# Merged high/low router weights with a summing reduce, a shared residual-bias add, per-tile norm signalling, and a rescheduled weight split

A Trainium2 kernel in raw Bass, reviewed for correctness before it was run.

## The reference

~~~python
import numpy as np
import jax
import jax.numpy as jnp
def _softmax(x, axis=-1):
    return jax.nn.softmax(x, axis=axis)
def _gelu(x):
    return jax.nn.gelu(x, approximate=True)
def _silu(x):
    return jax.nn.silu(x)
def _sigmoid(x):
    return jax.nn.sigmoid(x)
def _layernorm(x, axis=-1, eps=1e-05):
    m = jnp.mean(x, axis=axis, keepdims=True)
    v = jnp.var(x, axis=axis, keepdims=True)
    return (x - m) / jnp.sqrt(v + eps)
def _scatter_add(tgt, idx, src, axis=0):
    return tgt.at[idx].add(src)
def _segment_sum(src, seg, n):
    return jax.ops.segment_sum(src, seg, n)
kernel_name = 'mk_xattn_ffn_d1_seqx_r8_1d647a'
def setup_inputs(seed: int=0):
    np.random.seed(seed)
    _w = jnp.asarray
    def _rec_inputs():
        import jax
        import jax.numpy as jnp
        _rk = jax.random.key(seed)
        x = -0.0005207 + 1.001 * jax.random.normal(jax.random.fold_in(_rk, 1), (2, 512, 128), jnp.float32)
        _lenS = 512 - jax.random.randint(jax.random.fold_in(_rk, 7), (2,), 0, max(1, 512 // 4) + 1, jnp.int32)
        _lenS2 = 77 - jax.random.randint(jax.random.fold_in(_rk, 8), (2,), 0, max(1, 77 // 4) + 1, jnp.int32)
        _ctx_1024P = jax.random.normal(jax.random.fold_in(_rk, 11), (2, 16, 128), jnp.float32)
        _ctx_1024c = jax.random.dirichlet(jax.random.fold_in(_rk, 511), 0.3 * jnp.ones((16,), jnp.float32), (2, 77))
        _ctx_1024t = jnp.einsum('bsk,bkd->bsd', _ctx_1024c, _ctx_1024P)
        _ctx_1024t = _ctx_1024t * jax.lax.rsqrt(jnp.mean(jnp.square(_ctx_1024t)) + 1e-12) * 0.953939
        ctx_1024 = -0.000514642 + 1.00011 * (_ctx_1024t + 0.3 * jax.random.normal(jax.random.fold_in(_rk, 611), (2, 77, 128), jnp.float32))
        return (x, ctx_1024)
    x, ctx_1024 = _rec_inputs()
    def _L0_xattn_setup():
        import jax, jax.numpy as jnp
        import numpy as np
        EMBED_DIM = 128
        NUM_HEADS = 16
        HEAD_DIM = EMBED_DIM // NUM_HEADS
        WINDOW = 64
        def apply_rope(x):
            B, H, S, d = x.shape
            half = d // 2
            pos = jnp.arange(S, dtype=x.dtype)
            freqs = 1.0 / 10000.0 ** (jnp.arange(half, dtype=x.dtype) / half)
            ang = pos[:, None] * freqs[None, :]
            cos, sin = (jnp.cos(ang), jnp.sin(ang))
            x1, x2 = (x[..., :half], x[..., half:])
            return jnp.concatenate([x1 * cos - x2 * sin, x1 * sin + x2 * cos], axis=-1)
        def _forward(query, key, value, q_w, q_b, k_w, k_b, v_w, v_b, o_w, o_b):
            B, S_q, D = query.shape
            S_k = key.shape[1]
            H, d, W = (NUM_HEADS, HEAD_DIM, WINDOW)
            q = (query @ q_w.T + q_b).reshape(B, S_q, H, d).transpose(0, 2, 1, 3)
            k = (key @ k_w.T + k_b).reshape(B, S_k, H, d).transpose(0, 2, 1, 3)
            v = (value @ v_w.T + v_b).reshape(B, S_k, H, d).transpose(0, 2, 1, 3)
            q = apply_rope(q) * d ** (-0.5)
            k = apply_rope(k)
            q_pos = jnp.arange(S_q)[:, None]
            offsets = jnp.arange(-W, 1)[None, :]
            idx = q_pos + offsets
            local_mask = (idx < 0) | (idx >= S_k)
            gidx = jnp.clip(idx, 0, S_k - 1)
            k_win = k[:, :, gidx, :]
            v_win = v[:, :, gidx, :]
            scores = jnp.einsum('bhqd,bhqwd->bhqw', q, k_win)
            mask = local_mask[None, None, :, :]
            scores = jnp.where(mask, -jnp.inf, scores)
            m = jnp.max(scores, axis=-1, keepdims=True)
            m = jnp.where(jnp.isfinite(m), m, 0.0)
            e = jnp.exp(scores - m)
            denom = jnp.sum(e, axis=-1, keepdims=True)
            probs = jnp.where(denom > 0, e / jnp.where(denom > 0, denom, 1.0), 0.0)
            ctx = jnp.einsum('bhqw,bhqwd->bhqd', probs, v_win)
            ctx = ctx.transpose(0, 2, 1, 3).reshape(B, S_q, D)
            return ctx @ o_w.T + o_b
        key = jax.random.key(seed)
        ks = jax.random.split(key, 12)
        B, S, D = (1, 256, EMBED_DIM)
        scale = 1.0 / np.sqrt(D)
        inp = {'query': jax.random.normal(ks[0], (B, S, D), jnp.float32), 'key': jax.random.normal(ks[1], (B, S, D), jnp.float32), 'value': jax.random.normal(ks[2], (B, S, D), jnp.float32), 'q_w': jax.random.normal(ks[3], (D, D), jnp.float32) * scale, 'q_b': jax.random.normal(ks[4], (D,), jnp.float32) * 0.01, 'k_w': jax.random.normal(ks[5], (D, D), jnp.float32) * scale, 'k_b': jax.random.normal(ks[6], (D,), jnp.float32) * 0.01, 'v_w': jax.random.normal(ks[7], (D, D), jnp.float32) * scale, 'v_b': jax.random.normal(ks[8], (D,), jnp.float32) * 0.01, 'o_w': jax.random.normal(ks[9], (D, D), jnp.float32) * scale, 'o_b': jax.random.normal(ks[10], (D,), jnp.float32) * 0.01}
        return inp
    _L0_xattn_all = _L0_xattn_setup()
    _L0_xattn_in = {k: v for k, v in _L0_xattn_all.items() if k in ('q_w', 'q_b', 'k_w', 'k_b', 'v_w', 'v_b', 'o_w', 'o_b')}
    del _L0_xattn_all
    def _L0_ffn_setup():
        import jax, jax.numpy as jnp
        import numpy as np
        B, S, D = (1, 256, 128)
        E, K, F = (8, 2, 176)
        NS = 2
        SCALE = 2.5
        def _swiglu_mlp(x, wg, wu, wd):
            return jax.nn.silu(x @ wg) * (x @ wu) @ wd
        key = jax.random.key(seed)
        ks = jax.random.split(key, 8)
        s = 0.02
        return {'hidden_states': jax.random.normal(ks[0], (B, S, D), jnp.float32), 'gate_w': jax.random.normal(ks[1], (E, D), jnp.float32) * s, 'w_gate': jax.random.normal(ks[2], (E, D, F), jnp.float32) * s, 'w_up': jax.random.normal(ks[3], (E, D, F), jnp.float32) * s, 'w_down': jax.random.normal(ks[4], (E, F, D), jnp.float32) * s, 'sw_gate': jax.random.normal(ks[5], (D, F * NS), jnp.float32) * s, 'sw_up': jax.random.normal(ks[6], (D, F * NS), jnp.float32) * s, 'sw_down': jax.random.normal(ks[7], (F * NS, D), jnp.float32) * s}
    _L0_ffn_all = _L0_ffn_setup()
    _L0_ffn_in = {k: v for k, v in _L0_ffn_all.items() if k in ('gate_w', 'w_gate', 'w_up', 'w_down', 'sw_gate', 'sw_up', 'sw_down')}
    del _L0_ffn_all
    return {'x': x, 'ctx_1024': ctx_1024, 'L0_xattn_q_w': _L0_xattn_in['q_w'], 'L0_xattn_q_b': _L0_xattn_in['q_b'], 'L0_xattn_k_w': _L0_xattn_in['k_w'], 'L0_xattn_k_b': _L0_xattn_in['k_b'], 'L0_xattn_v_w': _L0_xattn_in['v_w'], 'L0_xattn_v_b': _L0_xattn_in['v_b'], 'L0_xattn_o_w': _L0_xattn_in['o_w'], 'L0_xattn_o_b': _L0_xattn_in['o_b'], 'L0_ffn_gate_w': _L0_ffn_in['gate_w'], 'L0_ffn_w_gate': _L0_ffn_in['w_gate'], 'L0_ffn_w_up': _L0_ffn_in['w_up'], 'L0_ffn_w_down': _L0_ffn_in['w_down'], 'L0_ffn_sw_gate': _L0_ffn_in['sw_gate'], 'L0_ffn_sw_up': _L0_ffn_in['sw_up'], 'L0_ffn_sw_down': _L0_ffn_in['sw_down']}
def reference(x, ctx_1024, L0_xattn_q_w, L0_xattn_q_b, L0_xattn_k_w, L0_xattn_k_b, L0_xattn_v_w, L0_xattn_v_b, L0_xattn_o_w, L0_xattn_o_b, L0_ffn_gate_w, L0_ffn_w_gate, L0_ffn_w_up, L0_ffn_w_down, L0_ffn_sw_gate, L0_ffn_sw_up, L0_ffn_sw_down):
    import jax
    import jax.numpy as jnp
    def _L0_xattn_ref(query, key, value, q_w, q_b, k_w, k_b, v_w, v_b, o_w, o_b):
        import jax, jax.numpy as jnp
        import numpy as np
        EMBED_DIM = 128
        NUM_HEADS = 16
        HEAD_DIM = EMBED_DIM // NUM_HEADS
        WINDOW = 64
        def apply_rope(x):
            B, H, S, d = x.shape
            half = d // 2
            pos = jnp.arange(S, dtype=x.dtype)
            freqs = 1.0 / 10000.0 ** (jnp.arange(half, dtype=x.dtype) / half)
            ang = pos[:, None] * freqs[None, :]
            cos, sin = (jnp.cos(ang), jnp.sin(ang))
            x1, x2 = (x[..., :half], x[..., half:])
            return jnp.concatenate([x1 * cos - x2 * sin, x1 * sin + x2 * cos], axis=-1)
        def _forward(query, key, value, q_w, q_b, k_w, k_b, v_w, v_b, o_w, o_b):
            B, S_q, D = query.shape
            S_k = key.shape[1]
            H, d, W = (NUM_HEADS, HEAD_DIM, WINDOW)
            q = (query @ q_w.T + q_b).reshape(B, S_q, H, d).transpose(0, 2, 1, 3)
            k = (key @ k_w.T + k_b).reshape(B, S_k, H, d).transpose(0, 2, 1, 3)
            v = (value @ v_w.T + v_b).reshape(B, S_k, H, d).transpose(0, 2, 1, 3)
            q = apply_rope(q) * d ** (-0.5)
            k = apply_rope(k)
            q_pos = jnp.arange(S_q)[:, None]
            offsets = jnp.arange(-W, 1)[None, :]
            idx = q_pos + offsets
            local_mask = (idx < 0) | (idx >= S_k)
            gidx = jnp.clip(idx, 0, S_k - 1)
            k_win = k[:, :, gidx, :]
            v_win = v[:, :, gidx, :]
            scores = jnp.einsum('bhqd,bhqwd->bhqw', q, k_win)
            mask = local_mask[None, None, :, :]
            scores = jnp.where(mask, -jnp.inf, scores)
            m = jnp.max(scores, axis=-1, keepdims=True)
            m = jnp.where(jnp.isfinite(m), m, 0.0)
            e = jnp.exp(scores - m)
            denom = jnp.sum(e, axis=-1, keepdims=True)
            probs = jnp.where(denom > 0, e / jnp.where(denom > 0, denom, 1.0), 0.0)
            ctx = jnp.einsum('bhqw,bhqwd->bhqd', probs, v_win)
            ctx = ctx.transpose(0, 2, 1, 3).reshape(B, S_q, D)
            return ctx @ o_w.T + o_b
        return _forward(query, key, value, q_w, q_b, k_w, k_b, v_w, v_b, o_w, o_b)
    def _L0_ffn_ref(hidden_states, gate_w, w_gate, w_up, w_down, sw_gate, sw_up, sw_down):
        import jax, jax.numpy as jnp
        import numpy as np
        B, S, D = (1, 256, 128)
        E, K, F = (8, 2, 176)
        NS = 2
        SCALE = 2.5
        def _swiglu_mlp(x, wg, wu, wd):
            return jax.nn.silu(x @ wg) * (x @ wu) @ wd
        identity = hidden_states
        x = hidden_states.reshape(-1, hidden_states.shape[-1])
        T = x.shape[0]
        logits = x.astype(jnp.float32) @ gate_w.astype(jnp.float32).T
        scores = jax.nn.softmax(logits, axis=-1)
        topk_w, topk_i = jax.lax.top_k(scores, K)
        topk_w = topk_w / (topk_w.sum(-1, keepdims=True) + 1e-20) * SCALE
        combine = jnp.zeros((T, E), jnp.float32).at[jnp.arange(T)[:, None], topk_i].set(topk_w)
        g = jax.nn.silu(jnp.einsum('td,edf->etf', x, w_gate)) * jnp.einsum('td,edf->etf', x, w_up)
        expert_out = jnp.einsum('etf,efd->etd', g, w_down)
        y = jnp.einsum('te,etd->td', combine, expert_out).astype(x.dtype)
        y = y.reshape(identity.shape)
        return y + _swiglu_mlp(identity, sw_gate, sw_up, sw_down)
    x = x + _L0_xattn_ref(_layernorm(x, axis=-1), ctx_1024, ctx_1024, L0_xattn_q_w, L0_xattn_q_b, L0_xattn_k_w, L0_xattn_k_b, L0_xattn_v_w, L0_xattn_v_b, L0_xattn_o_w, L0_xattn_o_b)
    x = x + _L0_ffn_ref(_layernorm(x, axis=-1), L0_ffn_gate_w, L0_ffn_w_gate, L0_ffn_w_up, L0_ffn_w_down, L0_ffn_sw_gate, L0_ffn_sw_up, L0_ffn_sw_down)
    return x
_drawn_inputs = setup_inputs
def setup_inputs(seed=0):
    import zlib
    import numpy as np
    out = dict(_drawn_inputs(seed))
    spreads = {}
    factors = {'L0_xattn_q_b': 8.0,
     'L0_xattn_k_b': 28.362,
     'L0_xattn_v_b': 8.0,
     'L0_xattn_o_b': 5.165,
     'L0_ffn_gate_w': 5.558,
     'L0_ffn_w_gate': 4.865,
     'L0_ffn_w_up': 4.818,
     'L0_ffn_w_down': 4.828,
     'L0_ffn_sw_gate': 6.106,
     'L0_ffn_sw_up': 6.088,
     'L0_ffn_sw_down': 6.086}
    for name, (base, spread) in spreads.items():
        noise = np.random.default_rng([zlib.crc32(name.encode()), seed]).standard_normal(out[name].shape)
        drawn = base * np.exp(spread * noise) if base else spread * noise
        out[name] = jnp.asarray(drawn.astype(out[name].dtype))
    for name, factor in factors.items():
        out[name] = (out[name] * factor).astype(out[name].dtype)
    return out
~~~

## The kernel before

This version passed the check below.

Parts that the change does not touch are left out, as marked.

~~~python
from contextlib import ExitStack
import numpy as np
import concourse.bass as bass
from concourse import mybir
F32 = mybir.dt.float32
F32R = mybir.dt.float32r
BF16 = mybir.dt.bfloat16
ALU = mybir.AluOpType
ACT = mybir.ActivationFunctionType
AX = mybir.AxisListType
P = 128
D = 128
NB = 2
S = 512
S_CTX = 77
WINDOW = 64
H = 16
DH = D // H
E = 8
F = 176
FS = 2 * F
HID = E * F + FS
NCH = -(-HID // P)
NEXP = E * F // P
NSH = NCH - NEXP
NARROW = FS - (NSH - 1) * P
assert NEXP * P == E * F
CW = 3 * P
GT = 4 * P
HALVES = [slice(0, GT // 2), slice(GT // 2, GT)]
LAST = 2 * NCH - 1
LN_EPS = 1e-5
TOP_SCALE = 2.5
TOP_EPS = 1e-20
MASKED = -1e30
TILES = [
# ... lines 37 to 45 left out
NT = len(TILES)
GROUPS = [[3, 4, 5, 6], [7, 0, 1, 2]]
ATT_ROWS = [128, 128, 64]
NQ = sum(ATT_ROWS)
QCOL = [0, 128, 256]
# ... lines 51 to 54 left out
STEPS = [(0, g) for g in range(4)] + [(1, g) for g in range(4)] + [(2, 0)]
# ... lines 56 to 63 left out
AW, AW_W = columns(ctxT=NB * S_CTX, kw=D, kws=D, vw=D, ctx2T=NB * R2, bias=4, gw=E, qw=D, qws=D, ow=D)
CB_W = P + S_CTX + NK2
def build(nc, x, attw, c1, c2, cbf, sel, rows, wall, out):
    with ExitStack() as ctx:
        def sb(name, shape, dt=F32):
            return ctx.enter_context(nc.sbuf_tensor(name, shape, dt))
        def sem(name):
            return ctx.enter_context(nc.semaphore(name))
        xr = sb("xr", [P, NT, D])
        attw_sb = sb("attw_sb", [P, AW_W])
        c1_sb = sb("c1_sb", [P, C1_W])
        c2_sb = sb("c2_sb", [P, C2_W])
        cb = sb("cb", [P, CB_W], BF16)
        ob = sb("ob", [P, D])
        vb = sb("vb", [P, D])
        sel_sb = sb("sel_sb", [2 * E, NEXP, P])
        sel_r = sb("sel_r", [2 * E, NEXP, P], F32R)
        w = sb("w", [P, NCH, CW])
        w_hi = sb("w_hi", [P, NCH, CW], F32R)
        w_lo = sb("w_lo", [P, NCH, CW], F32R)
        gw_hi = sb("gw_hi", [P, E], F32R)
        gw_lo = sb("gw_lo", [P, E], F32R)
        stats = sb("stats", [P, NT + 3, 6])
        mv = sb("mv", [P, NT + 3, 2])
        rstd = sb("rstd", [P, NT + 3])
        xn = sb("xn", [P, NT + 3, D])
        xn1T = sb("xn1T", [P, NQ])
        q2 = sb("q2", [P, NQ])
        qT = sb("qT", [P, NQ])
        k2 = sb("k2", [P, NB * S_CTX])
        kT = sb("kT", [P, NB * S_CTX])
# ... lines 95 to 97 left out
        vbd2 = sb("vbd2", [R2, NB, 2, H2, DH + 1])
        smax = sb("smax", [P, 8, 4])
        smax2 = sb("smax2", [64, H])
        prob = sb("prob", [P, 8, 4, S_CTX])
        prob2 = sb("prob2", [64, H, NK2])
        probT = sb("probT", [R2, 2, 4 * P])
        rden = sb("rden", [P, 3, H])
        cn = sb("cn", [P, 3, D])
        cT = sb("cT", [P, 3, P])
        lmax = sb("lmax", [P, 2, 4])
        lexp = sb("lexp", [P, 2, 4, E])
        lsum = sb("lsum", [P, 2, 4])
        lrec = sb("lrec", [P, 2, 4])
        lp = sb("lp", [P, 2, 4, E])
        ldif = sb("ldif", [P, 2, 4, E, E])
        lrank = sb("lrank", [P, 2, 4, E])
        lsel = sb("lsel", [P, 2, 4, E])
        tsum = sb("tsum", [P, 2, 4])
        trec = sb("trec", [P, 2, 4])
# ... lines 117 to 119 left out
        spread = sb("spread", [P, NEXP, GT])
        xT_hi = sb("xT_hi", [P, 2, GT], F32R)
        xT_lo = sb("xT_lo", [P, 2, GT], F32R)
        xrT = sb("xrT", [P, 2, GT])
        sg = sb("sg", [P, 3, GT])
# ... lines 125 to 128 left out
        bank = [ctx.enter_context(nc.psum_tensor(f"bank{i}", [P, 512], F32)) for i in range(8)]
        gate_ps, up_ps, down_ps, spread_ps = bank[0], bank[1:3], bank[3], (bank[4], bank[7])
        att = bank[5:8]
        scores_ps = att[0:2]
        pT_ps = [att[2], att[0]]
        ctx_ps = [att[1], bank[4], att[1]]
        TC, PC = 256, 384
        ld_xf, ld_xa, ld_x7 = sem("ld_xf"), sem("ld_xa"), sem("ld_x7")
        ld_attw, ld_c1, ld_c2, ld_cb = sem("ld_attw"), sem("ld_c1"), sem("ld_c2"), sem("ld_cb")
        ld_ob, ld_vb, ld_sel = sem("ld_ob"), sem("ld_vb"), sem("ld_sel")
        W_LOADS = [(0, 1), (1, 3), (3, 6), (6, 10), (10, NCH)]
        ld_w = [sem(f"ld_w{i}") for i in range(len(W_LOADS))]
        stored = sem("stored")
        dve_raw, pool_raw = sem("dve_raw"), sem("pool_raw")
        xr_ready = sem("xr_ready")
        var_ready, rstd_ready = sem("var_ready"), sem("rstd_ready")
        pool_gw, sel_ready, w_hi_ready = sem("pool_gw"), sem("sel_ready"), sem("w_hi_ready")
        w0_lo_ready, w_lo_ready = sem("w0_lo_ready"), sem("w_lo_ready")
        xn1_ready, xn1T_ps, xn1T_ready = sem("xn1_ready"), sem("xn1T_ps"), sem("xn1T_ready")
        k_ps, v_ps, q_ps = sem("k_ps"), sem("v_ps"), sem("q_ps")
        kT_ready, q_ready = sem("kT_ready"), sem("q_ready")
        kbd0_ready, kbd1_ready = sem("kbd0_ready"), sem("kbd1_ready")
        v_ready, v2_ready = sem("v_ready"), sem("v2_ready")
        scores_done, scores_read, prob_ready = sem("scores_done"), sem("scores_read"), sem("prob_ready")
        pT_done, pT_read, ctx_done = sem("pT_done"), sem("pT_read"), sem("ctx_done")
        cn_ready, cT_ps, cT_ready = sem("cn_ready"), sem("cT_ps"), sem("cT_ready")
        o_ps, x1_ready = sem("o_ps"), sem("x1_ready")
        xn_ready = sem("xn_ready")
        xT_ps, xT_hi_ready, xT_lo_ready = sem("xT_ps"), sem("xT_hi_ready"), sem("xT_lo_ready")
        xrT_ps, xrT_ready = sem("xrT_ps"), sem("xrT_ready")
        logit_ps, logit_read, lexp_ready, comb_ready = sem("logit_ps"), sem("logit_read"), sem("lexp_ready"), sem("comb_ready")
        combT_ps, combT_ready, spread_done, spread_ready = (sem(n) for n in ("combT_ps", "combT_ready", "spread_done", "spread_ready"))
        gate_done, silu_done, scaled, up_done = sem("gate_done"), sem("silu_done"), sem("scaled"), sem("up_done")
# ... lines 162 to 178 left out
        def _(sp):
            sp.dma_start(xr[:, 3:7, :], x[:, 3:7, :]).then_inc(ld_xf, 16)
            sp.dma_start(c1_sb[:], c1).then_inc(ld_c1, 16)
            sp.dma_start(w[:, 0:1, :], wall[:, 0:1, :]).then_inc(ld_w[0], 16)
            sp.dma_start(c2_sb[:], c2).then_inc(ld_c2, 16)
            for i, (a, b) in list(enumerate(W_LOADS))[1:]:
# ... lines 185 to 190 left out
                if i == 3:
                    sp.dma_start(xr[:, 7:8, :], x[:, 7:8, :]).then_inc(ld_x7, 16)
            for g in range(2):
                for half in range(2):
# ... lines 195 to 199 left out
        def _(pool):
            n_raw, n_var = [0], [0]
            def then(ins):
                n_raw[0] += 1
                ins.then_inc(pool_raw, 1)
                pool.wait_ge(pool_raw, n_raw[0])
            def make_rstd(a, b):
                n_var[0] += 1
                pool.wait_ge(var_ready, n_var[0])
                then(nc.gpsimd.tensor_scalar(rstd[:, a:b], mv[:, a:b, 1], LN_EPS, None, ALU.add))
                nc.gpsimd.tensor_tensor(rstd[:, a:b], rstd[:, a:b], cc["half"][:, 0:b - a], ALU.pow).then_inc(rstd_ready, 1)
            def weights_low(c):
                pool.wait_ge(w_hi_ready, c + 1)
                nc.gpsimd.tensor_tensor(w_lo[:, c, :], w[:, c, :], w_hi[:, c, :].bitcast(F32), ALU.subtract).then_inc(w_lo_ready, 1)
            def block_keys():
                pool.wait_ge(kT_ready, 1)
                nc.gpsimd.tensor_tensor(kbd[:, 1], kT[:, None, S_CTX:2 * S_CTX].to_broadcast([P, H, S_CTX]),
                                        cc["m16"][:, :, None].to_broadcast([P, H, S_CTX]), ALU.mult).then_inc(kbd1_ready, 1)
            def block_last_values():
                pool.wait_ge(v_ready, 1)
                m8 = cc["m8"][0:R2, None, :]
                bd = vbd2[:].rearrange("r b j h d -> r (b j) h d")
                nc.gpsimd.tensor_copy(bd[:, :, :, DH], m8.to_broadcast([R2, 2 * NB, H2]))
                nc.gpsimd.tensor_tensor(bd[:, :, :, 0:DH], v2[:].rearrange("r b (j h d) -> r (b j) h d", j=2, h=H2),
                                        m8[:, :, :, None].to_broadcast([R2, 2 * NB, H2, DH]), ALU.mult).then_inc(v2_ready, 1)
            pool.wait_ge(ld_c1, 16)
            make_rstd(3, 7)
            make_rstd(NT, NT + 3)
            pool.wait_ge(ld_attw, 16)
            then(nc.gpsimd.tensor_copy(gw_hi[:], aw["gw"]))
            nc.gpsimd.tensor_tensor(gw_lo[:], aw["gw"], gw_hi[:].bitcast(F32), ALU.subtract).then_inc(pool_gw, 1)
            for c in range(1, AHEAD - 1):
                weights_low(c)
            block_keys()
            weights_low(AHEAD - 1)
            for m in range(2 * NCH):
                c = m % NCH
                if c >= NSH:
                    pool.wait_ge(silu_done, m + 1)
                    pool.wait_ge(spread_ready, scaled_before(m) + 1)
                    if m >= 3:
                        pool.wait_ge(hid_done, m - 2)
                    nc.gpsimd.tensor_tensor(sc[:, m % 3, :], sg[:, m % 3, :], spread[:, c - NSH, :],
                                            ALU.mult).then_inc(scaled, 1)
                if m in HIGH_UNITS:
                    weights_low(AHEAD + HIGH_UNITS.index(m))
                if m == 3:
                    block_last_values()
                if m == 7:
                    make_rstd(7, 8)
                for t in range(3):
                    if m == steps_at("project", t) // 2:
                        make_rstd(t, t + 1)
        @block.scalar
        def _(act):
            act.dma_start(ob[:], rows[0:1, :].partition_broadcast(P)).then_inc(ld_ob, 16)
            act.dma_start(xr[:, 0:3, :], x[:, 0:3, :]).then_inc(ld_xa, 16)
            act.dma_start(attw_sb[:], attw).then_inc(ld_attw, 16)
            def weights_high(c):
                if c in [a for a, _ in W_LOADS]:
                    act.wait_ge(ld_w[[a for a, _ in W_LOADS].index(c)], 16)
                nc.scalar.copy(w_hi[:, c, :], w[:, c, :]).then_inc(w_hi_ready, 1)
            def xT_high(g):
                act.wait_ge(xT_ps, g + 1)
                nc.scalar.copy(xT_hi[:, g, :], att[0][:, :]).then_inc(xT_hi_ready, 1)
            def xrT_copy(g):
                act.wait_ge(xrT_ps, g + 1)
                nc.scalar.copy(xrT[:, g, :], att[2][:, :]).then_inc(xrT_ready, 1)
            def route_exp(g):
                act.wait_ge(logit_read, g + 1)
                nc.scalar.activation(lexp[:, g], lexp[:, g], ACT.Exp).then_inc(lexp_ready, 1)
            def combT_copy(g):
                act.wait_ge(combT_ps, g + 1)
# ... lines 273 to 278 left out
            def attend_exp(steps):
                for s in steps:
                    p = prob[:, s] if s < 8 else prob2[:]
                    act.wait_ge(scores_read, s + 1)
                    nc.scalar.activation(p, p, ACT.Exp).then_inc(prob_ready, 1)
            def select(n):
                part = slice(SEL_PARTS[n], SEL_PARTS[n + 1])
                act.wait_ge(ld_sel, 16)
# ... lines 287 to 295 left out
                act.wait_ge(hid_done, m + 1)
                if m >= 4:
                    act.wait_ge(down_done, m - 3)
                nc.scalar.copy(hid_hi[0:wc, m % 4, :], hid[0:wc, m % 3, :]).then_inc(hi_done, 1)
            def ctxT_copy(t):
                r = ATT_ROWS[t]
                act.wait_ge(cT_ps, t + 1)
                nc.scalar.copy(cT[:, t, 0:r], ctx_ps[t][:, TC:TC + r]).then_inc(cT_ready, 1)
            weights_high(0)
            weights_high(1)
            xT_high(0)
            weights_high(2)
            act.wait_ge(xn1T_ps, 1)
            nc.scalar.copy(xn1T[:], down_ps[:, 0:NQ]).then_inc(xn1T_ready, 1)
            xrT_copy(0)
            for c in range(3, AHEAD):
                weights_high(c)
            select(0)
            route_exp(0)
            for m in range(2 * NCH):
                if m == EXP_UNIT:
                    attend_exp(range(3, 9))
                if m == NCH:
                    route_exp(1)
                silu(m)
                for i in (2 * m, 2 * m + 1):
                    if i == 2 * EXP_UNIT - 1:
                        attend_exp(range(3))
                    spread_at(i, spread_copy)
                    for step, n in ATTENTION.get(i, []):
                        if step == "turn_ctx":
                            ctxT_copy(n)
                if m == NCH - 1:
                    xT_high(1)
                if 2 * m + 2 in COMB_AT:
                    combT_copy(m // NCH)
                if m >= 1:
                    hidden_high(m - 1)
                if m in SEL_UNITS:
                    select(SEL_UNITS.index(m) + 1)
                if m in HIGH_UNITS:
                    weights_high(AHEAD + HIGH_UNITS.index(m))
                if m == NCH:
                    xrT_copy(1)
            for h, cols in enumerate(HALVES):
                act.wait_ge(last_hid, h + 1)
                if h == 0:
                    act.wait_ge(down_done, LAST - 3)
                nc.scalar.copy(hid_hi[:, LAST % 4, cols], hid[:, LAST % 3, cols]).then_inc(last_hi, 1)
        @block.vector
        def _(dve):
            n_raw, n_rstd = [0], [0]
            def mark(ins):
                n_raw[0] += 1
                ins.then_inc(dve_raw, 1)
                return n_raw[0]
            def then(ins):
                dve.wait_ge(dve_raw, mark(ins))
            def norm_stats(tiles, at):
                for i, t in enumerate(tiles):
                    last = nc.vector.bn_stats(stats[:, at + i, :], xr[:, t, :])
                then(last)
                for i in range(len(tiles)):
                    last = nc.vector.bn_aggr(mv[:, at + i, :], stats[:, at + i, :])
                last.then_inc(var_ready, 1)
            def normalise(tiles, at):
                n_rstd[0] += 1
                dve.wait_ge(rstd_ready, n_rstd[0])
                for i, t in enumerate(tiles):
                    last = nc.vector.tensor_scalar(xn[:, at + i, :], xr[:, t, :], mv[:, at + i, 0:1],
                                                   rstd[:, at + i:at + i + 1], ALU.subtract, ALU.mult)
                return last
            def add_ob(a, b):
                return nc.vector.tensor_tensor(xr[:, a:b, :], xr[:, a:b, :],
                                               ob[:, None, :].to_broadcast([P, b - a, D]), ALU.add)
            def xT_low(g):
                dve.wait_ge(xT_hi_ready, g + 1)
                nc.vector.tensor_tensor(xT_lo[:, g, :], att[0][:, :], xT_hi[:, g, :].bitcast(F32),
                                        ALU.subtract).then_inc(xT_lo_ready, 1)
            def logit_bank(g):
                return (up_ps[1], att[1])[g][:, 0:4 * E]
            def route_sub(g):
                dve.wait_ge(logit_ps, g + 1)
                lg = logit_bank(g).rearrange("p (t e) -> p t e", t=4)
                then(nc.vector.tensor_reduce(lmax[:, g, :], lg, AX.X, ALU.max))
                nc.vector.tensor_tensor(lexp[:, g], lg, lmax[:, g, :, None].to_broadcast([P, 4, E]),
                                        ALU.subtract).then_inc(logit_read, 1)
            def route(g):
                dve.wait_ge(lexp_ready, g + 1)
                flat = ldif[:, g].rearrange("p t e j -> p t (e j)")
                summed = mark(nc.vector.tensor_reduce(lsum[:, g, :], lexp[:, g], AX.X, ALU.add))
                differ = mark(nc.vector.tensor_tensor(ldif[:, g], lexp[:, g, :, None, :].to_broadcast([P, 4, E, E]),
                                                      lexp[:, g, :, :, None].to_broadcast([P, 4, E, E]), ALU.subtract))
                dve.wait_ge(dve_raw, summed)
                inverse = mark(nc.vector.reciprocal(lrec[:, g, :], lsum[:, g, :]))
                dve.wait_ge(dve_raw, differ)
                before = mark(nc.vector.tensor_tensor(flat, flat, cc["thr"][:, None, :].to_broadcast([P, 4, E * E]), ALU.is_ge))
                dve.wait_ge(dve_raw, inverse)
                nc.vector.tensor_tensor(lp[:, g], lexp[:, g], lrec[:, g, :, None].to_broadcast([P, 4, E]), ALU.mult)
                dve.wait_ge(dve_raw, before)
                then(nc.vector.tensor_reduce(lrank[:, g], ldif[:, g], AX.X, ALU.add))
                then(nc.vector.scalar_tensor_tensor(out=lsel[:, g], in0=lrank[:, g], scalar=1.5, in1=lp[:, g],
                                                    op0=ALU.is_lt, op1=ALU.mult))
# ... lines 399 to 405 left out
                nc.vector.tensor_tensor(comb2[:, g, :, E:2 * E], comb[:, g], comb2[:, g, :, 0:E],
                                        ALU.subtract).then_inc(comb_ready, 1)
            def rope(dst, b, in1, in2, bias1, bias2, cos, sin):
                nc.vector.scalar_tensor_tensor(out=dst, in0=in1, scalar=bias1, in1=cos, op0=ALU.add, op1=ALU.mult)
                then(nc.vector.scalar_tensor_tensor(out=b, in0=in2, scalar=bias2, in1=sin, op0=ALU.add, op1=ALU.mult))
                return nc.vector.tensor_tensor(dst, dst, b, ALU.add)
            def keys():
                dve.wait_ge(k_ps, 1)
                dve.wait_ge(ld_c2, 16)
                rope(kT[:], k2[:], att[1][:, 0:nk], att[1][:, nk:2 * nk],
                     aw["bias"][:, 2:3], aw["bias"][:, 3:4], cc["cosk"], cc["sink"]).then_inc(kT_ready, 1)
            def block_keys():
                dve.wait_ge(kT_ready, 1)
                nc.vector.tensor_tensor(kbd[:, 0], kT[:, None, 0:S_CTX].to_broadcast([P, H, S_CTX]),
                                        cc["m16"][:, :, None].to_broadcast([P, H, S_CTX]), ALU.mult).then_inc(kbd0_ready, 1)
            def queries():
                dve.wait_ge(q_ps, 1)
                rope(qT[:], q2[:], down_ps[:, 0:NQ], att[0][:, 0:NQ],
                     aw["bias"][:, 0:1], aw["bias"][:, 1:2], cc["cosq"], cc["sinq"]).then_inc(q_ready, 1)
            def values():
                dve.wait_ge(v_ps, 1)
# ... lines 427 to 429 left out
                for b in range(NB):
                    last = nc.vector.tensor_tensor(
                        vaug[:, b, :, 0:DH],
                        spread_ps[0][0:S_CTX, b * D:(b + 1) * D].rearrange("k (h d) -> k h d", h=H),
                        vb[0:S_CTX, :].rearrange("k (h d) -> k h d", h=H), ALU.add)
                last.then_inc(v_ready, 1)
            def softmax_max(s):
                dve.wait_ge(scores_done, s + 1)
# ... lines 438 to 443 left out
                then(nc.vector.tensor_reduce(top, sc_, AX.X, ALU.max))
                nc.vector.tensor_tensor(dst, sc_, top[:, :, None].to_broadcast(shape), ALU.subtract).then_inc(scores_read, 1)
            def probT_copy(p):
                dve.wait_ge(pT_done, p + 1)
# ... lines 448 to 451 left out
            def ctx_norm(t):
# ... lines 453 to 456 left out
                nc.vector.tensor_tensor(cn[0:r, t, :].rearrange("q (h d) -> q h d", h=H), cv[:, :, 0:DH],
                                        rden[0:r, t, :, None].to_broadcast([r, H, DH]), ALU.mult).then_inc(cn_ready, 1)
            def add_attention(t):
                r = ATT_ROWS[t]
# ... lines 461 to 467 left out
            def hidden(m):
# ... lines 469 to 478 left out
                s = (sc if c >= NSH else sg)[0:wc, m % 3, :]
                nc.vector.tensor_tensor(hid[0:wc, m % 3, :], s, up_ps[m % 2][0:wc, :], ALU.mult).then_inc(hid_done, 1)
            def hidden_low(m):
                wc = width(m % NCH)
# ... lines 483 to 485 left out
                nc.vector.tensor_tensor(hid_lo[0:wc, m % 4, :], hid[0:wc, m % 3, :],
                                        hid_hi[0:wc, m % 4, :].bitcast(F32), ALU.subtract).then_inc(lo_done, 1)
            def hidden_last():
                m, s = LAST, LAST % 3
# ... lines 490 to 493 left out
                for cols in HALVES:
                    nc.vector.tensor_tensor(hid[:, s, cols], sc[:, s, cols], up_ps[m % 2][:, cols], ALU.mult).then_inc(last_hid, 1)
                for h, cols in enumerate(HALVES):
                    dve.wait_ge(last_hi, h + 1)
                    nc.vector.tensor_tensor(hid_lo[:, m % 4, cols], hid[:, s, cols], hid_hi[:, m % 4, cols].bitcast(F32),
                                            ALU.subtract).then_inc(last_lo, 1)
            def finish(g):
                dve.wait_ge(down_done, NCH * (g + 1))
                dve.wait_ge(xrT_ready, g + 1)
                for half in range(2):
                    cols = slice(256 * half, 256 * half + 256)
                    nc.vector.tensor_tensor(xrT[:, g, cols], down_ps[:, cols], xrT[:, g, cols], ALU.add).then_inc(y_ready, 1)
            nc.vector.memset(vaug[:], 1.0)
            dve.wait_ge(ld_xf, 16)
            dve.wait_ge(ld_ob, 16)
            then(add_ob(3, 7))
            norm_stats([3, 4, 5, 6], 3)
            dve.wait_ge(ld_xa, 16)
            norm_stats([0, 1, 2], NT)
            normalise([3, 4, 5, 6], 3).then_inc(xn_ready, 1)
            dve.wait_ge(w_hi_ready, 1)
            nc.vector.tensor_tensor(w_lo[:, 0, :], w[:, 0, :], w_hi[:, 0, :].bitcast(F32),
                                    ALU.subtract).then_inc(w0_lo_ready, 1)
            normalise([0, 1, 2], NT).then_inc(xn1_ready, 1)
            xT_low(0)
            dve.wait_ge(xn1_ready, 1)
            add_ob(0, 3)
            keys()
            route_sub(0)
            values()
            block_keys()
            for m in range(2 * NCH):
                g, c = divmod(m, NCH)
                if m == NCH:
                    route_sub(1)
                    route(1)
                if m == NCH + 2:
                    finish(0)
                for i in (2 * m, 2 * m + 1):
                    for step, n in ATTENTION.get(i - 2, []):
                        if step == "project":
                            normalise([n], n).then_inc(xn_ready, 1)
                    for step, n in ATTENTION.get(i, []):
                        if step == "scores":
                            softmax_max(n)
                        if step == "turn_probs":
                            probT_copy(n)
                        if step == "context" and n in (3, 7, 8):
                            ctx_norm(min(n // 4, 2))
                        if step == "project":
                            add_attention(n)
                if m == 9:
                    normalise([7], 7).then_inc(xn_ready, 1)
                if m == LAST:
                    hidden_last()
                    break
                if m == NCH:
                    hidden_low(m - 1)
                hidden(m)
                if m == NCH - 2:
                    xT_low(1)
                if m not in (0, NCH):
# ... lines 556 to 560 left out
                if m == 7:
                    dve.wait_ge(ld_x7, 16)
                    then(add_ob(7, 8))
                    norm_stats([7], 7)
            finish(1)
        @block.tensor
        def _(pe):
            def turn_x(g):
                for i, t in enumerate(GROUPS[g]):
                    last = nc.tensor.transpose(att[0][:, i * P:(i + 1) * P], xn[:, t, :], ident)
                last.then_inc(xT_ps, 1)
            def turn_xr(g):
                for i, t in enumerate(GROUPS[g]):
                    last = nc.tensor.transpose(att[2][:, i * P:(i + 1) * P], xr[:, t, :], ident)
                last.then_inc(xrT_ps, 1)
            def logits(g):
                bl = (up_ps[1], att[1])[g]
                pe.wait_ge(xT_lo_ready, g + 1)
                for i in range(4):
                    o, c = bl[:, i * E:(i + 1) * E], slice(i * P, (i + 1) * P)
                    nc.tensor.matmul(o, xT_hi[:, g, c], gw_hi[:], start=True, stop=False)
                    nc.tensor.matmul(o, xT_hi[:, g, c], gw_lo[:], start=False, stop=False)
                    last = nc.tensor.matmul(o, xT_lo[:, g, c], gw_hi[:], start=False, stop=True)
                last.then_inc(logit_ps, 1)
            def turn_comb(g):
                pe.wait_ge(comb_ready, g + 1)
                if g == 0:
                    pe.wait_ge(v_ready, 1)
                for i in range(4):
                    last = nc.tensor.transpose(spread_ps[0][0:2 * E, i * P:(i + 1) * P], comb2[:, g, i, :], ident)
                last.then_inc(combT_ps, 1)
            def spread_comb(n):
                g, c = divmod(n, NEXP)
# ... lines 594 to 598 left out
                if g == 0 and c in SEL_PARTS:
                    pe.wait_ge(sel_ready, SEL_PARTS.index(c) + 1)
                nc.tensor.matmul(spread_ps[c % 2][:, :], sel_r[:, c, :], combT[:, g, :], start=True, stop=True).then_inc(spread_done, 1)
            def product(dst, c, cols, g, done):
                wh, wl = w_hi[:, c, cols], w_lo[:, c, cols]
                nc.tensor.matmul(dst, wh, xT_hi[:, g, :], start=True, stop=False)
                nc.tensor.matmul(dst, wh, xT_lo[:, g, :], start=False, stop=False)
                nc.tensor.matmul(dst, wl, xT_hi[:, g, :], start=False, stop=True).then_inc(done, 1)
            def gate(m):
                g, c = divmod(m, NCH)
# ... lines 609 to 626 left out
            def down_last():
# ... lines 628 to 633 left out
                pe.wait_ge(last_lo, 2)
                nc.tensor.matmul(down_ps[:, :], wh, hid_lo[:, LAST % 4, :], start=False, stop=True).then_inc(down_done, 1)
            def down(m):
                g, c = divmod(m, NCH)
# ... lines 638 to 647 left out
                pe.wait_ge(lo_done, m + 1)
                nc.tensor.matmul(down_ps[:, :], wh, hl, start=False, stop=(c == NCH - 1)).then_inc(down_done, 1)
            def scores(s):
                t, g = STEPS[s]
# ... lines 652 to 660 left out
                if t < 2:
                    nc.tensor.matmul(dst[:, 0:4 * S_CTX], identb, mask01[:, None, :].to_broadcast([P, 4, S_CTX]),
                                     start=True, stop=False, skip_group_check=True)
                    nc.tensor.matmul(dst[:, 0:4 * S_CTX], qT[:, QCOL[t]:QCOL[t] + P],
                                     kbd[:, t, 4 * g:4 * g + 4, :].rearrange("p h k -> p (h k)"),
                                     start=False, stop=True, skip_group_check=True).then_inc(scores_done, 1)
                    return
                nc.tensor.matmul(dst[0:64, 0:H * NK2], identb[0:64, 0:64], mask2[0:64, None, :].to_broadcast([64, H, NK2]),
                                 start=True, stop=False, skip_group_check=True)
                for b, q0, q1_ in batches(t):
                    last = nc.tensor.matmul(dst[q0:q1_, 0:H * NK2], qT[:, QCOL[t] + q0:QCOL[t] + q1_],
                                            kbd[:, b, :, KEY2:S_CTX], start=False, stop=True, skip_group_check=True)
                last.then_inc(scores_done, 1)
            def turn_probs(p):
                pe.wait_ge(prob_ready, p + 1 if p < 8 else 9)
# ... lines 676 to 683 left out
                else:
                    for j in range(2):
                        last = nc.tensor.transpose(pT_ps[p % 2][0:R2, j * 64:(j + 1) * 64],
                                                   prob2[:, j * H2:(j + 1) * H2, :].rearrange("q h k -> q (h k)"), ident[0:64, 0:64])
                last.then_inc(pT_done, 1)
            def context(p):
                t = min(p // 4, 2)
# ... lines 691 to 700 left out
                else:
                    for hh in range(4):
                        h = 4 * (p % 4) + hh
                        last = nc.tensor.matmul(ctx_ps[t][:, h * (DH + 1):(h + 1) * (DH + 1)],
                                                probT[0:S_CTX, p % 2, hh * P:(hh + 1) * P], vaug[:, t, h, :],
                                                start=True, stop=True)
                last.then_inc(ctx_done, 1)
            def turn_ctx(t):
                r = ATT_ROWS[t]
                pe.wait_ge(cn_ready, t + 1)
                nc.tensor.transpose(ctx_ps[t][:, TC:TC + r], cn[0:r, t, :], ident[0:r, 0:r]).then_inc(cT_ps, 1)
            def project_out(t):
                r = ATT_ROWS[t]
                pe.wait_ge(cT_ready, t + 1)
                nc.tensor.matmul(ctx_ps[t][0:r, PC:PC + D], cT[:, t, 0:r], aw["ow"], start=True, stop=True).then_inc(o_ps, 1)
            pe.wait_ge(ld_attw, 16)
            nc.tensor.matmul(att[1][:, 0:nk], aw["kw"], aw["ctxT"], start=True, stop=True)
            nc.tensor.matmul(att[1][:, nk:2 * nk], aw["kws"], aw["ctxT"], start=True, stop=True).then_inc(k_ps, 1)
            pe.wait_ge(ld_c1, 16)
            pe.wait_ge(xn_ready, 1)
            turn_x(0)
            for keys_T, r, at in (("ctxT", S_CTX, 0), ("ctx2T", R2, NB * D)):
                for b in range(NB):
                    last = nc.tensor.matmul(spread_ps[0][0:r, at + b * D:at + (b + 1) * D],
                                            aw[keys_T][:, b * r:(b + 1) * r], aw["vw"], start=True, stop=True)
            last.then_inc(v_ps, 1)
            pe.wait_ge(xn1_ready, 1)
            for t in range(3):
                r = ATT_ROWS[t]
                last = nc.tensor.transpose(down_ps[:, QCOL[t]:QCOL[t] + r], xn[0:r, NT + t, :], ident[0:r, 0:r])
            last.then_inc(xn1T_ps, 1)
            turn_xr(0)
            for m in range(2 * NCH):
                g, c = divmod(m, NCH)
                for i in (2 * m, 2 * m + 1):
                    if i == 0:
                        pe.wait_ge(pool_gw, 1)
                        logits(0)
                    if i in COMB_AT:
                        turn_comb(g)
                    if i % 2 == 0:
                        gate(m)
                    else:
                        up(m)
                    if i == 1:
                        pe.wait_ge(xn1T_ready, 1)
                        nc.tensor.matmul(down_ps[:, 0:NQ], aw["qw"], xn1T[:], start=True, stop=True)
                        nc.tensor.matmul(att[0][:, 0:NQ], aw["qws"], xn1T[:], start=True, stop=True).then_inc(q_ps, 1)
                    if i == 2 * NCH - 2:
                        pe.wait_ge(xn_ready, 5)
                        turn_x(1)
                    spread_at(i, spread_comb)
                    for step, n in ATTENTION.get(i, []):
                        {"scores": scores, "turn_probs": turn_probs, "context": context,
                         "turn_ctx": turn_ctx, "project": project_out, "down": down}[step](n)
                for n in {EXP_UNIT: [], NCH: [m - 3, m - 2], NCH + 1: [m - 2], NCH + 2: [],
                          2 * NCH - 1: [m - 3, m - 2, m - 1]}.get(m, [m - 3]):
                    if n >= 0:
                        down(n)
                if m == NCH - 1:
                    turn_xr(1)
                    logits(1)
            down_last()
AHEAD = 5
HIGH_UNITS = [0, 1, 3, 4, 5, 7, 8, 9, 10]
assert AHEAD + len(HIGH_UNITS) == NCH
COMB_AT = [6, 2 * NCH + 4]
SEL_PARTS = [0, 3, 7, NEXP]
SEL_UNITS = [3, 4]
SPREAD_AT = [[7, 7, 8, 8, 9, 9, 10, 10, 11, 12, 13],
             [5, 6, 7, 8, 9, 10, 11, 12, 13, 14, 15]]
EXP_UNIT = 7
SCORES_AT = [8, 8, 9, 10, 10, 11, 12, 12, 13]
ATTENTION = {i: [("scores", n) for n in range(9) if SCORES_AT[n] == i] for i in SCORES_AT} | {
    15: [("turn_probs", 0), ("turn_probs", 1), ("down", EXP_UNIT - 3), ("context", 0), ("turn_probs", 2), ("context", 1), ("turn_probs", 3), ("context", 2)],
    16: [("turn_probs", 4), ("context", 3)],
    17: [("turn_probs", 5), ("context", 4)],
    18: [("turn_probs", 6), ("context", 5), ("turn_ctx", 0)],
# ... lines 779 to 793 left out
def rope_tables(pos, scale):
# ... lines 795 to 798 left out
    cos = np.tile(np.concatenate([cos, cos]), (H, 1)) * scale
    sin = np.tile(np.concatenate([-sin, sin]), (H, 1)) * scale
    return cos.astype(np.float32), sin.astype(np.float32)
def constants():
# ... lines 803 to 813 left out
    cos, sin = rope_tables(np.tile(np.arange(S_CTX), NB), 1.0)
# ... lines 815 to 832 left out
    sel = (np.tile(np.arange(E), 2)[:, None, None] == feature[None] // F).astype(np.float32)
    return c1, c2, cbf, sel
def kernel(**inputs):
# ... lines 836 to 865 left out
    args = [nc.dram_tensor(n, v.shape, mybir.dt.from_np(v.dtype), kind="ExternalInput").ap() for n, v in arrays.items()]
    args.append(nc.dram_tensor("outT", (D, 2, 4 * P), F32, kind="ExternalOutput").ap())
# ... lines 868 to 879 left out
~~~

## The change

The change shortens the kernel's start. GpSimd takes half of the first output-bias add, and TensorE begins transposing each normalised tile as soon as that tile is signalled. The router's high and low weights sit side by side, so each tile's logits need two matmuls instead of three, and VectorE sums the two halves into `lg`. The splits of weight chunks 3 and 4, and the first part of the selector copy, move into the unit loop through `SPLIT_AT` and `SEL_UNITS`, so ScalarE reaches the routing exponential sooner.

~~~diff
--- before.py
+++ after.py
@@ -80,10 +80,9 @@
         sel_r = sb("sel_r", [2 * E, NEXP, P], F32R)
         w = sb("w", [P, NCH, CW])
         w_hi = sb("w_hi", [P, NCH, CW], F32R)
         w_lo = sb("w_lo", [P, NCH, CW], F32R)
-        gw_hi = sb("gw_hi", [P, E], F32R)
-        gw_lo = sb("gw_lo", [P, E], F32R)
+        gw_hl = sb("gw_hl", [P, 2 * E], F32R)
         stats = sb("stats", [P, NT + 3, 6])
         mv = sb("mv", [P, NT + 3, 2])
         rstd = sb("rstd", [P, NT + 3])
         xn = sb("xn", [P, NT + 3, D])
@@ -103,8 +102,9 @@
         probT = sb("probT", [R2, 2, 4 * P])
         rden = sb("rden", [P, 3, H])
         cn = sb("cn", [P, 3, D])
         cT = sb("cT", [P, 3, P])
+        lg = sb("lg", [P, 2, 4, E])
         lmax = sb("lmax", [P, 2, 4])
         lexp = sb("lexp", [P, 2, 4, E])
         lsum = sb("lsum", [P, 2, 4])
         lrec = sb("lrec", [P, 2, 4])
@@ -139,9 +139,9 @@
         W_LOADS = [(0, 1), (1, 3), (3, 6), (6, 10), (10, NCH)]
         ld_w = [sem(f"ld_w{i}") for i in range(len(W_LOADS))]
         stored = sem("stored")
         dve_raw, pool_raw = sem("dve_raw"), sem("pool_raw")
-        xr_ready = sem("xr_ready")
+        pool_added = sem("pool_added")
         var_ready, rstd_ready = sem("var_ready"), sem("rstd_ready")
         pool_gw, sel_ready, w_hi_ready = sem("pool_gw"), sem("sel_ready"), sem("w_hi_ready")
         w0_lo_ready, w_lo_ready = sem("w0_lo_ready"), sem("w_lo_ready")
         xn1_ready, xn1T_ps, xn1T_ready = sem("xn1_ready"), sem("xn1T_ps"), sem("xn1T_ready")
@@ -221,18 +221,20 @@
                 bd = vbd2[:].rearrange("r b j h d -> r (b j) h d")
                 nc.gpsimd.tensor_copy(bd[:, :, :, DH], m8.to_broadcast([R2, 2 * NB, H2]))
                 nc.gpsimd.tensor_tensor(bd[:, :, :, 0:DH], v2[:].rearrange("r b (j h d) -> r (b j) h d", j=2, h=H2),
                                         m8[:, :, :, None].to_broadcast([R2, 2 * NB, H2, DH]), ALU.mult).then_inc(v2_ready, 1)
+            pool.wait_ge(ld_xf, 16)
+            pool.wait_ge(ld_ob, 16)
+            nc.gpsimd.tensor_tensor(xr[:, 5:7, :], xr[:, 5:7, :], ob[:, None, :].to_broadcast([P, 2, D]), ALU.add).then_inc(pool_added, 1)
             pool.wait_ge(ld_c1, 16)
             make_rstd(3, 7)
             make_rstd(NT, NT + 3)
             pool.wait_ge(ld_attw, 16)
-            then(nc.gpsimd.tensor_copy(gw_hi[:], aw["gw"]))
-            nc.gpsimd.tensor_tensor(gw_lo[:], aw["gw"], gw_hi[:].bitcast(F32), ALU.subtract).then_inc(pool_gw, 1)
-            for c in range(1, AHEAD - 1):
-                weights_low(c)
+            then(nc.gpsimd.tensor_copy(gw_hl[:, 0:E], aw["gw"]))
+            nc.gpsimd.tensor_tensor(gw_hl[:, E:2 * E], aw["gw"], gw_hl[:, 0:E].bitcast(F32), ALU.subtract).then_inc(pool_gw, 1)
+            weights_low(1)
+            weights_low(2)
             block_keys()
-            weights_low(AHEAD - 1)
             for m in range(2 * NCH):
                 c = m % NCH
                 if c >= NSH:
                     pool.wait_ge(silu_done, m + 1)
@@ -240,10 +242,10 @@
                     if m >= 3:
                         pool.wait_ge(hid_done, m - 2)
                     nc.gpsimd.tensor_tensor(sc[:, m % 3, :], sg[:, m % 3, :], spread[:, c - NSH, :],
                                             ALU.mult).then_inc(scaled, 1)
-                if m in HIGH_UNITS:
-                    weights_low(AHEAD + HIGH_UNITS.index(m))
+                for c in SPLIT_AT.get(m, []):
+                    weights_low(c)
                 if m == 3:
                     block_last_values()
                 if m == 7:
                     make_rstd(7, 8)
@@ -301,17 +303,14 @@
                 r = ATT_ROWS[t]
                 act.wait_ge(cT_ps, t + 1)
                 nc.scalar.copy(cT[:, t, 0:r], ctx_ps[t][:, TC:TC + r]).then_inc(cT_ready, 1)
             weights_high(0)
+            xT_high(0)
             weights_high(1)
-            xT_high(0)
             weights_high(2)
             act.wait_ge(xn1T_ps, 1)
             nc.scalar.copy(xn1T[:], down_ps[:, 0:NQ]).then_inc(xn1T_ready, 1)
             xrT_copy(0)
-            for c in range(3, AHEAD):
-                weights_high(c)
-            select(0)
             route_exp(0)
             for m in range(2 * NCH):
                 if m == EXP_UNIT:
                     attend_exp(range(3, 9))
@@ -331,11 +330,11 @@
                     combT_copy(m // NCH)
                 if m >= 1:
                     hidden_high(m - 1)
                 if m in SEL_UNITS:
-                    select(SEL_UNITS.index(m) + 1)
-                if m in HIGH_UNITS:
-                    weights_high(AHEAD + HIGH_UNITS.index(m))
+                    select(SEL_UNITS.index(m))
+                for c in SPLIT_AT.get(m, []):
+                    weights_high(c)
                 if m == NCH:
                     xrT_copy(1)
             for h, cols in enumerate(HALVES):
                 act.wait_ge(last_hid, h + 1)
@@ -363,8 +362,10 @@
                 dve.wait_ge(rstd_ready, n_rstd[0])
                 for i, t in enumerate(tiles):
                     last = nc.vector.tensor_scalar(xn[:, at + i, :], xr[:, t, :], mv[:, at + i, 0:1],
                                                    rstd[:, at + i:at + i + 1], ALU.subtract, ALU.mult)
+                    if at < NT:
+                        last.then_inc(xn_ready, 1)
                 return last
             def add_ob(a, b):
                 return nc.vector.tensor_tensor(xr[:, a:b, :], xr[:, a:b, :],
                                                ob[:, None, :].to_broadcast([P, b - a, D]), ALU.add)
@@ -372,14 +373,14 @@
                 dve.wait_ge(xT_hi_ready, g + 1)
                 nc.vector.tensor_tensor(xT_lo[:, g, :], att[0][:, :], xT_hi[:, g, :].bitcast(F32),
                                         ALU.subtract).then_inc(xT_lo_ready, 1)
             def logit_bank(g):
-                return (up_ps[1], att[1])[g][:, 0:4 * E]
+                return (up_ps[1], att[1])[g][:, 0:8 * E]
             def route_sub(g):
                 dve.wait_ge(logit_ps, g + 1)
-                lg = logit_bank(g).rearrange("p (t e) -> p t e", t=4)
-                then(nc.vector.tensor_reduce(lmax[:, g, :], lg, AX.X, ALU.max))
-                nc.vector.tensor_tensor(lexp[:, g], lg, lmax[:, g, :, None].to_broadcast([P, 4, E]),
+                then(nc.vector.tensor_reduce(lg[:, g], logit_bank(g).rearrange("p (t s e) -> p t e s", t=4, s=2), AX.X, ALU.add))
+                then(nc.vector.tensor_reduce(lmax[:, g, :], lg[:, g], AX.X, ALU.max))
+                nc.vector.tensor_tensor(lexp[:, g], lg[:, g], lmax[:, g, :, None].to_broadcast([P, 4, E]),
                                         ALU.subtract).then_inc(logit_read, 1)
             def route(g):
                 dve.wait_ge(lexp_ready, g + 1)
                 flat = ldif[:, g].rearrange("p t e j -> p t (e j)")
@@ -505,13 +506,21 @@
                     nc.vector.tensor_tensor(xrT[:, g, cols], down_ps[:, cols], xrT[:, g, cols], ALU.add).then_inc(y_ready, 1)
             nc.vector.memset(vaug[:], 1.0)
             dve.wait_ge(ld_xf, 16)
             dve.wait_ge(ld_ob, 16)
-            then(add_ob(3, 7))
-            norm_stats([3, 4, 5, 6], 3)
+            added = mark(add_ob(3, 5))
+            dve.wait_ge(dve_raw, added)
+            for t in range(3, 7):
+                if t == 5:
+                    dve.wait_ge(pool_added, 1)
+                last = nc.vector.bn_stats(stats[:, t, :], xr[:, t, :])
+            then(last)
+            for t in range(3, 7):
+                last = nc.vector.bn_aggr(mv[:, t, :], stats[:, t, :])
+            last.then_inc(var_ready, 1)
             dve.wait_ge(ld_xa, 16)
             norm_stats([0, 1, 2], NT)
-            normalise([3, 4, 5, 6], 3).then_inc(xn_ready, 1)
+            normalise([3, 4, 5, 6], 3)
             dve.wait_ge(w_hi_ready, 1)
             nc.vector.tensor_tensor(w_lo[:, 0, :], w[:, 0, :], w_hi[:, 0, :].bitcast(F32),
                                     ALU.subtract).then_inc(w0_lo_ready, 1)
             normalise([0, 1, 2], NT).then_inc(xn1_ready, 1)
@@ -531,9 +540,9 @@
                     finish(0)
                 for i in (2 * m, 2 * m + 1):
                     for step, n in ATTENTION.get(i - 2, []):
                         if step == "project":
-                            normalise([n], n).then_inc(xn_ready, 1)
+                            normalise([n], n)
                     for step, n in ATTENTION.get(i, []):
                         if step == "scores":
                             softmax_max(n)
                         if step == "turn_probs":
@@ -542,9 +551,9 @@
                             ctx_norm(min(n // 4, 2))
                         if step == "project":
                             add_attention(n)
                 if m == 9:
-                    normalise([7], 7).then_inc(xn_ready, 1)
+                    normalise([7], 7)
                 if m == LAST:
                     hidden_last()
                     break
                 if m == NCH:
@@ -566,8 +575,9 @@
         @block.tensor
         def _(pe):
             def turn_x(g):
                 for i, t in enumerate(GROUPS[g]):
+                    pe.wait_ge(xn_ready, 4 * g + i + 1)
                     last = nc.tensor.transpose(att[0][:, i * P:(i + 1) * P], xn[:, t, :], ident)
                 last.then_inc(xT_ps, 1)
             def turn_xr(g):
                 for i, t in enumerate(GROUPS[g]):
@@ -576,12 +586,11 @@
             def logits(g):
                 bl = (up_ps[1], att[1])[g]
                 pe.wait_ge(xT_lo_ready, g + 1)
                 for i in range(4):
-                    o, c = bl[:, i * E:(i + 1) * E], slice(i * P, (i + 1) * P)
-                    nc.tensor.matmul(o, xT_hi[:, g, c], gw_hi[:], start=True, stop=False)
-                    nc.tensor.matmul(o, xT_hi[:, g, c], gw_lo[:], start=False, stop=False)
-                    last = nc.tensor.matmul(o, xT_lo[:, g, c], gw_hi[:], start=False, stop=True)
+                    o, c = bl[:, 2 * i * E:2 * (i + 1) * E], slice(i * P, (i + 1) * P)
+                    nc.tensor.matmul(o, xT_hi[:, g, c], gw_hl[:], start=True, stop=False)
+                    last = nc.tensor.matmul(o, xT_lo[:, g, c], gw_hl[:], start=False, stop=True)
                 last.then_inc(logit_ps, 1)
             def turn_comb(g):
                 pe.wait_ge(comb_ready, g + 1)
                 if g == 0:
@@ -716,9 +725,8 @@
             pe.wait_ge(ld_attw, 16)
             nc.tensor.matmul(att[1][:, 0:nk], aw["kw"], aw["ctxT"], start=True, stop=True)
             nc.tensor.matmul(att[1][:, nk:2 * nk], aw["kws"], aw["ctxT"], start=True, stop=True).then_inc(k_ps, 1)
             pe.wait_ge(ld_c1, 16)
-            pe.wait_ge(xn_ready, 1)
             turn_x(0)
             for keys_T, r, at in (("ctxT", S_CTX, 0), ("ctx2T", R2, NB * D)):
                 for b in range(NB):
                     last = nc.tensor.matmul(spread_ps[0][0:r, at + b * D:at + (b + 1) * D],
@@ -746,9 +754,8 @@
                         pe.wait_ge(xn1T_ready, 1)
                         nc.tensor.matmul(down_ps[:, 0:NQ], aw["qw"], xn1T[:], start=True, stop=True)
                         nc.tensor.matmul(att[0][:, 0:NQ], aw["qws"], xn1T[:], start=True, stop=True).then_inc(q_ps, 1)
                     if i == 2 * NCH - 2:
-                        pe.wait_ge(xn_ready, 5)
                         turn_x(1)
                     spread_at(i, spread_comb)
                     for step, n in ATTENTION.get(i, []):
                         {"scores": scores, "turn_probs": turn_probs, "context": context,
@@ -760,14 +767,12 @@
                 if m == NCH - 1:
                     turn_xr(1)
                     logits(1)
             down_last()
-AHEAD = 5
-HIGH_UNITS = [0, 1, 3, 4, 5, 7, 8, 9, 10]
-assert AHEAD + len(HIGH_UNITS) == NCH
+SPLIT_AT = {0: [3, 4], 1: [5, 6], 3: [7], 4: [8], 5: [9], 7: [10], 8: [11], 9: [12], 10: [13]}
 COMB_AT = [6, 2 * NCH + 4]
 SEL_PARTS = [0, 3, 7, NEXP]
-SEL_UNITS = [3, 4]
+SEL_UNITS = [1, 3, 4]
 SPREAD_AT = [[7, 7, 8, 8, 9, 9, 10, 10, 11, 12, 13],
              [5, 6, 7, 8, 9, 10, 11, 12, 13, 14, 15]]
 EXP_UNIT = 7
 SCORES_AT = [8, 8, 9, 10, 10, 11, 12, 12, 13]
~~~

## The check

The check is the build for the chip, then a run in the instruction-level simulator with its race detector on. The run must end, and the outputs must be finite and agree with the reference within bounds. The ways it can end:

A. it passes
B. a data race: two accesses to the same memory (SBUF, PSUM or DRAM) that nothing orders, a PSUM bank conflict among them
C. a semaphore race: a wait that different increments can meet, or an increment or clear that is not ordered with a wait and can change what the wait sees
D. deadlock or hang: instructions wait on each other for ever, whether the build finds the cycle, the simulator stops, or the run times out
E. NaN or inf turns up in an output or on the way
F. wrong values: finite, but they differ from the reference by more than the check allows
G. a read of memory that was never written or still holds another tile's data, or an access out of bounds
H. the build refuses the kernel: no space, an operand or instruction that the hardware rules do not allow, or a check of the builder such as low-precision accumulation
I. the chip stops the program with an error

## The review, before the run

**turn_x waits and the reuse of bank 5 (least trusted).**
- `normalise` now increments `xn_ready` once per tile when `at < NT`. The first call gives 4, and tile 7 plus tiles 0, 1 and 2 give 4 more, 8 in all. The call at `NT` is excluded and keeps only `xn1_ready`.
- `turn_x` waits for `4 * g + i + 1`, which is 1..4 and then 5..8.
- For group 1, `GROUPS[1]` is `[7, 0, 1, 2]`. Tile 7 is normalised at m == 9. Tile 0 is normalised two half-units after its projection. `turn_ctx` 0 is at i = 18 and no projection is listed at 16 or 17, so tile 7 comes first and the order matches.
- The first transpose of `turn_x(1)` now writes `att[0]` after count 5, where it used to wait for every tile. Earlier readers of that bank are the score reads and `probT_copy` of odd p.
- DVE runs `xT_low(1)` in unit NCH-2 = 12, so tile 2 must be normalised by i = 25 and projected by i = 23. PE has therefore passed `project_out(2)` and its `cT_ready` wait before i = 26. That wait descends from `ctx_norm(2)`, which follows those DVE reads, so the bank is ordered.

**Split bias add.**
- Pool writes `xr[:, 5:7]` and DVE writes `xr[:, 3:5]`, which are disjoint.
- Both engines wait for `ld_xf` and `ld_ob`.
- DVE waits for `pool_added` before `bn_stats` of tile 5. PE's `turn_xr(0)` inherits the order through `xn_ready` 4.
- The written-out statistics use the same slots 3..6 and still give one `var_ready` increment.

**Router.**
- Pool writes `gw_hl[:, 0:E]`, waits through `then`, then writes the low half and increments `pool_gw`. PE waits for it.
- Each tile's group uses 16 columns, 64 in the bank, and is opened and closed before the next. A later start clears written-bits but not data (the Trainium skill, "PSUM — Partial Sum Buffer").
- `"p (t s e) -> p t e s"` with t=4, s=2 gives e=8. The reduce over s yields hi·hi + lo·hi + hi·lo + lo·lo, which is the full product.
- `lg` has its own slot per group. Each dependent step goes through `then`, and `logit_read` follows the only PSUM read.
- In group 1 the region widens from 32 to 64 columns. Attention's use of `att[1]` ended before tile 2 was normalised.

**Weight schedule.**
- NCH = 14. Chunks 0, 1 and 2 are split up front, and `SPLIT_AT` lists 3..13 once each in ascending order. `w_hi_ready` reaching `c + 1` therefore still means chunk c is done.
- Pool's units 0 to 2 have no expert product, so it reaches chunks 3–6 before blocking at m = 3.
- ACT makes chunks 3 and 4 at the end of unit 0 and chunks 5 and 6 at the end of unit 1. PE first uses chunk 3 at i = 6 and chunk 5 at i = 10. Later chunks keep their earlier units.
- The reused loop variable `c` is not read after the inner loop on either engine.

**Selector.** Parts 0, 1 and 2 are copied in units 1, 3 and 4. They are first needed at i = 7, 8 and 10, after those units.

**Start-up cycles.**
- ACT's `xT_high(0)` needs PE, then DVE's first normalise, then Pool's first `make_rstd`. None of these needs weight chunk 1.
- `route_exp(0)` needs `route_sub(0)`, `logits(0)` and `pool_gw`. Pool issues `pool_gw` before any weight wait. There is no cycle.

**Build.**
- `lg` adds 256 bytes per partition. The visible tensors plus estimates for the hidden ones come to about 211 KB against roughly 213 KB usable, so it fits, with little slack.
- The F32R operands are still produced as F32R.
- No visible line uses the removed names `gw_hi`, `AHEAD`, `HIGH_UNITS` or `xr_ready`.

**Numerics.** Only the rounding of the logits changes. A top-2 flip would need a near-exact tie.

A 88%, B 4%, C 1%, D 2%, E 0.5%, F 1.5%, G 0.5%, H 2%, I 0.5%.

Forecast: A

## The result

The version passed the check.

## Which parts matter

Each of these was run through the same check:

- the change without its part at lines 367 to 513 (from `return last`) of the kernel before: failed with a data race ("RaceCondition: Single-core race (core 0) / READ(xr) without proper synchronization with prior op WRITE(xr) which is DVE instruction #2, but this READ is only synchronized with DVE instructions through #0. / Prior Instruction I-521 : DVE TensorTensor wait:S[ld_ob]>=16 out=[dt.float32@xr_set+384:[[1024, 128], [1, 512]]] in=[dt.float32@xr_set+384:[[1024, 128], [1, 512]], dt.float32@ob_set:[[128, 128], [0, 4], [1, 128]]] op=AluOpType.add  update:S[dve_raw]++1")

## Why

The version passed. One further run tests a part of the change, and it concerns the shared bias add.

**Shared bias add.** Pool now updates tiles 5 and 6 with a `tensor_tensor` on `xr[:, 5:7, :]`. DVE updates tiles 3 and 4 with `added = mark(add_ob(3, 5))`. The ranges are disjoint, and both engines first wait for `ld_xf` and `ld_ob`. DVE then waits `dve.wait_ge(pool_added, 1)` before `bn_stats` reads tile 5.

Leaving out the part at lines 367 to 513 produced a data race. In that run the DVE add writes 512 elements per partition from offset 384, which is tiles 3 to 6 at 128 elements each. Pool's add reads and writes tiles 5 and 6 with no wait on DVE. The message does not name the reader, but "only synchronized with DVE instructions through #0" fits Pool's add. By the code those tiles would also have received the bias twice. The run stops at the first fault, so it says nothing of the rest of that part.

Placement matters too. Pool issues its add before `make_rstd(3, 7)`, which waits for `var_ready`. DVE waits for `pool_added` before it increments `var_ready`. With the add after `make_rstd`, each engine would wait for the other (not run).

**Counts on `xn_ready`.** `if at < NT:` gives one increment per tile: four from the first `normalise`, then one each for tiles 7, 0, 1 and 2. `turn_x` waits for `4 * g + i + 1`, so 1 to 4 and then 5 to 8. The call at `NT` adds nothing, and the old `.then_inc(xn_ready, 1)` is gone from every caller. If the three attention tiles also advanced the count, group 1 could be transposed before its tiles were ready (not run). `turn_xr(0)` comes after the wait for 4 in PE's order, so it also sees Pool's add.

**Router.** Pool writes the high half of `gw_hl`, waits through `then`, writes the low half and raises `pool_gw`, which PE awaits before `logits(0)`. Tile i uses columns 16i to 16i+15: eight high, then eight low. `"p (t s e) -> p t e s"` places the two halves innermost, and the reduce adds them into `lg`. The sum holds all four partial products, one more than before. Each tile's group closes before the next opens, so a later start flag, which clears written-bits but not data, does no harm.

**Weight schedule.** NCH is 14. Chunks 0 to 2 are split before the loop, and `SPLIT_AT` lists 3 to 13 once each in ascending order. Pool's `pool.wait_ge(w_hi_ready, c + 1)` reads a plain count, so it names chunk c only because of that order. If ACT alone took two chunks in swapped order, Pool could subtract a chunk not yet written (not run). ACT and Pool share the table and take its entries in the same order.

**Start-up.** ACT now calls `xT_high(0)` directly after `weights_high(0)`. `weights_high(0)`, which raises `w_hi_ready` to 1, still comes first on ACT, and DVE's first `normalise` waits for none of ACT's later copies, so no cycle forms.

**Not settled.** No run isolates the router merge, the schedule table, the moved selector copy or the reordered ACT start. Several waits stand in lines left out, so for those places the pass itself is the evidence. Nor does any run show a gain in time.

## On a chip

Whether the shared bias add saves time on a chip is open. By the Trainium skill, "SBUF — State Buffer", a VectorE instruction with two SBUF inputs contends with a GpSimd instruction that reads SBUF, and the later one blocks fully, so the two adds may run one after the other. This does not touch correctness, and no chip run is shown.

## The review in hindsight

The forecast was right. The step that decided the tested place was the pair of lines noting that `xr[:, 5:7]` and `xr[:, 3:5]` are disjoint and that DVE waits for `pool_added` before tile 5. The run without lines 367 to 513, which restores the old DVE range and drops the wait, failed with a race that names the full-range add.

The counts 1..4 and 5..8 against one increment per tile, and the ascending order of `SPLIT_AT`, were worked out from the code rather than assumed.

There is one small flaw. For bank 5 the review says "Earlier readers of that bank are the score reads and `probT_copy` of odd p". That omits `queries()`, `xT_high(0)` and `xT_low(0)`, which read `att[0]` near the start. They are ordered: `logits(0)` waits for `xT_lo_ready` before the `qws` matmul rewrites the bank, and the read in `queries()` precedes DVE's later reads of the bank. The conclusion stands.

## What to carry to other kernels

When one elementwise operation is divided between two engines, check that the first engine's range shrank by exactly what the second took, and that every reader of the moved part is ordered after the second engine. With the old range left in place and the wait gone, the run above failed with a data race. When one signal per batch becomes one per item, recount every increment and every wait. A wait on a running count identifies a particular item only if the producer works in that order.
